# A change to a kernel

A Trainium2 kernel in raw Bass. Each change is traced through the code before it is run; then its result is given, and at the end why.

## The inputs

From the reference program:

~~~python
kernel_name = 'mk_vit_tower_d1_tok_img1024_r4_d8f67f'
~~~

The reference program's inputs, by name, type and shape:

~~~text
x: float32 [16, 3, 96, 96]
L0_tok_W: float32 [256, 768]
L0_tok_b: float32 [256]
L0_tok_class_token: float32 [1, 1, 256]
L0_tok_pos_embedding: float32 [1, 37, 256]
L0_attn_w_q: float32 [256, 256]
L0_attn_w_k: float32 [256, 256]
L0_attn_w_v: float32 [256, 256]
L0_attn_w_o: float32 [256, 256]
L0_attn_rel_emb: float32 [65, 16]
L0_ffn_gate_w: float32 [32, 256]
L0_ffn_gate_bias: float32 [32]
L0_ffn_w_gate: float32 [32, 128, 256]
L0_ffn_w_up: float32 [32, 128, 256]
L0_ffn_w_down: float32 [32, 256, 128]
L0_ffn_sh_gate: float32 [256, 256]
L0_ffn_sh_up: float32 [256, 256]
L0_ffn_sh_down: float32 [256, 256]
~~~

## The kernel

This version passes the check below. Parts that the changes do not touch are left out, as marked.

~~~python
from contextlib import ExitStack
import numpy as np
import concourse.bass as bass
from concourse import mybir
F32 = mybir.dt.float32
F32R = mybir.dt.float32r
ALU = mybir.AluOpType
ACT = mybir.ActivationFunctionType
AX_X = mybir.AxisListType.X
B, L, D = 16, 37, 256
NP = L - 1
T = B * L
KP = 768 // 128
MC = D // 128
HB = B // 2
TH = HB * L
TP = HB * NP
HD = 16
E, INTER = 32, 128
NSH = 2
G, GE, TKG, TOPK = 8, 4, 4, 8
SCALE = 2.5
NEG = -1e18
EPS = 1e-5
IPS = 4
SPH = MC * HB // IPS
NSTEP = 2 * SPH
HPM = 3
MPI = 3
HR = HPM * L
CH = MPI * IPS
PAIR = 2 * L
IW = MPI * HR
DEPTH = 4
WARM_UP, FILL, TAIL_FILL = 4, 18, 5
LAG = 2
ZW = 2 * L - 1
YW = 3 * L - 1
ROW = CH * YW + L
STEP = HR * (ROW + 1)
NE = NSH + E
QD = 5
RING = 4
WE = 3 * 2 * 128
C_BIAS = 0
C_CLS = C_BIAS + MC
C_POS = C_CLS + MC
C_COS = C_POS + MC * L
C_SIN = C_COS + L
C_QM = C_SIN + L
C_OM = C_QM + 8
C_REL = C_OM + 2
C_GW = C_REL + L
C_GB = C_GW + MC * E
C_LOW = C_GB + E
C_EPS = C_LOW + G * G
C_ONE = C_EPS + 1
C_ID = C_ONE + 128
C_ALL = C_ID + 128
def build(nc, emb, cst, rel_v, wattn, wexp, out):
    zd = nc.dram_tensor("rel_scores", (NSTEP, STEP), F32)
    yd = nc.dram_tensor("probs", (NSTEP, STEP), F32)
    cd = nc.dram_tensor("combine", (E, T), F32).ap()
    with ExitStack() as ctx:
        def sem(name):
            return ctx.enter_context(nc.semaphore(name))
        def sb(name, shape, dt=F32, scope=ctx):
            return scope.enter_context(nc.sbuf_tensor(name, shape, dt))
        ps = ctx.enter_context(nc.psum_tensor("ps", [128, 8, 512], F32))
# ... lines 70 to 81 left out
        xlo = sb("xlo", [128, MC, T], F32R)
        attn = ExitStack()
        wat = sb("wat", [128, 4, MC, D], F32, attn)
        qk = sb("qk", [128, 2, MC, TH], F32, attn)
        qksw = sb("qksw", [128, 2, MC, TH], F32, attn)
        qkc = sb("qkc", [128, 2, MC, TH], F32, attn)
        qrot = sb("qrot", [128, MC, TH], F32, attn)
        ke = sb("ke", [128, MC, B, PAIR], F32, attn)
        ve = sb("ve", [PAIR, B, D], F32, attn)
        zb = sb("zb", [HR, DEPTH, CH, ZW], F32, attn)
        sc = sb("sc", [HR, DEPTH, CH, L], F32, attn)
        rl = sb("rl", [HR, DEPTH, CH, L], F32, attn)
        st_mx = sb("st_mx", [HR, CH], F32, attn)
        st_sum = sb("st_sum", [HR, CH], F32, attn)
        st_inv = sb("st_inv", [HR, DEPTH, CH], F32, attn)
        cth = sb("cth", [128, 2, IPS, L], F32, attn)
        ctxT = sb("ctxT", [128, MC, T], F32, attn)
        first = ExitStack()
        vt = sb("vt", [HR, 6, D], F32, first)
        first.close()
        pt = sb("pt", [PAIR, 2, IPS, IW], F32, attn)
        first = ExitStack()
        em = sb("em", [128, KP, D + 2 * TP], F32, first)
        first.close()
        qbd = sb("qbd", [128, MC, HB, IW], F32, attn)
        yb = sb("yb", [HR, DEPTH, CH, YW], F32, attn)
        attn.close()
        cb = sb("cb", [128, RING, T])
# ... lines 110 to 115 left out
        cT = sb("cT", [E, T])
        NT = T // PAIR
# ... lines 118 to 131 left out
        g_cw = sb("g_cw", [PAIR, NT, E])
# ... lines 133 to 145 left out
        sd_ready, rs_ready, xn_ready = sem("sd_ready"), sem("rs_ready"), sem("xn_ready")
# ... lines 147 to 154 left out
        exp_ready, den_ready, inv_ready, prob_ready = sem("exp_ready"), sem("den_ready"), sem("inv_ready"), sem("prob_ready")
# ... lines 156 to 160 left out
        combT_done, combT_ready = sem("combT_done"), sem("combT_ready")
# ... lines 162 to 166 left out
        silu_ready, gu_ready, act_ready = sem("silu_ready"), sem("gu_ready"), sem("act_ready")
        ahi_ready, alo_ready, out_ready = sem("ahi_ready"), sem("alo_ready"), sem("out_ready")
        def half(t):
            return slice(t * TH, (t + 1) * TH)
        def col(a, n):
            return cs[:, a:a + n]
# ... lines 173 to 175 left out
        def where(st):
            t, s, q = st // SPH, (st % SPH) // (HB // IPS), st % (HB // IPS)
            return t, s, t * HB + q * IPS
        QK_BANKS = ((4, 2), (6, 0))
        def score_banks(st):
            return 4 + 2 * (st % 2)
        def rows(dram, width, shift, st):
            return bass.AP(dram, st * STEP, [[L * (ROW + shift), HPM], [ROW, L], [1, CH * width]])
        def shifted_rows(dram, width, shift, st, start):
            return bass.AP(dram, st * STEP + start, [[ROW + shift, HR], [width, CH], [1, L]])
        block = ctx.enter_context(nc.Block())
        @block.sync
        def _(sp):
# ... lines 189 to 197 left out
            def scores_in(st):
                sp.wait_ge(z_out[st], 16)
                if st >= DEPTH:
                    sp.wait_ge(sum_ready, st - DEPTH + 1)
                sp.dma_start(rl[:, st % DEPTH, :, :], shifted_rows(zd, ZW, -1, st, L - 1)).then_inc(z_in[st], 16)
            def probs_out(st):
                sp.wait_ge(prob_ready, st + 1)
                sp.dma_start(rows(yd, YW, 1, st), yb[:, st % DEPTH, :, :].rearrange("p c k -> p (c k)")).then_inc(y_out[st], 16)
            def probs_in(st):
                sp.wait_ge(y_out[st], 16)
                sp.dma_start(yb[:, st % DEPTH, :, YW - L:YW], shifted_rows(yd, YW, 1, st, 0)).then_inc(y_in[st], 16)
            for st in range(DEPTH):
                scores_in(st)
                if st == 2:
                    probs_out(0)
            sp.wait_ge(v_copied, 6)
            for r in range(3):
                n = (B - r + 2) // 3
                sp.dma_start(ve[0:L, r:B:3, :], vt[r * L:(r + 1) * L, 0:n, :]).then_inc(v_moved, 16)
            probs_out(1)
            probs_in(0)
            for st in range(2, DEPTH):
                probs_out(st)
                probs_in(st - 1)
            for i in range(DEPTH, NSTEP):
                scores_in(i)
                if i != DEPTH + 1:
                    probs_in(i - 1 if i == DEPTH else i - 2)
                if i > DEPTH:
                    probs_out(i - 1)
            probs_in(NSTEP - 2)
            probs_out(NSTEP - 1)
            probs_in(NSTEP - 1)
            def weights(n, slot):
                sp.wait_ge(whi_ready, n - RING + 1)
                sp.wait_ge(wlo_ready, n - RING + 1)
                sp.dma_start(wst[:, slot, :], wexp[n] if type(n) is int else
                             wexp[bass.ds(n, 1)].rearrange("o p w -> (o p) w")).then_inc(wt_in[slot], 16)
            def combine(n, slot):
                sp.wait_ge(act_ready, 2 * (n - RING) + 3)
                row = cd[n - NSH:n - NSH + 1, :] if type(n) is int else cd[bass.ds(n - NSH, 1), :]
                sp.dma_start(cb[:, slot, :], row.broadcast_to([128, T])).then_inc(cb_in[slot], 16)
            weights(RING, 0)
            sp.wait_ge(combT_ready, 2)
            sp.dma_start(cd, cT[:, :]).then_inc(comb_out, 16)
            sp.wait_ge(comb_out, 16)
            for n in range(NSH + 1, RING):
# ... lines 245 to 253 left out
            for t in range(2):
                sp.wait_ge(out_ready, MC * (t + 1))
                sp.dma_start(out.rearrange("m p t -> p m t")[:, :, half(t)], oT[:, :, half(t)]).then_inc(out_done, 16)
            sp.wait_ge(out_done, 32)
        @block.tensor
        def _(pe):
            def mean(t, bank):
                for m in range(MC):
                    mm = nc.tensor.matmul(ps[:, bank, 0:TH], mean_w, hT[:, m, half(t)],
                                          start=(m == 0), stop=(m == MC - 1))
                mm.then_inc(mean_done, 1)
            def variance(k, t, bank):
                pe.wait_ge(sq_ready, 2 * k + t + 1)
                for m in range(MC):
                    mm = nc.tensor.matmul(ps[:, bank, 0:TH], mean_w, xn[:, m, half(t)],
                                          start=(m == 0), stop=(m == MC - 1))
                mm.then_inc(var_done, 1)
            def query_key(t, mat):
                bank = QK_BANKS[t][mat]
                for s in range(MC):
                    for m in range(MC):
                        mm = nc.tensor.matmul(ps[:, bank + s, 0:TH],
                                              wat[:, mat, m, s * 128:(s + 1) * 128], dT[:, m, half(t)],
                                              start=(m == 0), stop=(m == MC - 1))
                mm.then_inc(qk_done, 1)
            def keep_clock(count, bank):
                for _ in range(count):
                    nc.tensor.matmul(ps[:, bank, 0:256], idle[:, 0:128], idle[:, :], start=True, stop=True)
            def embed(t, arrived, chunks):
                for c in chunks:
                    pe.wait_ge(arrived[c], 16)
                    for m in range(MC):
                        mm = nc.tensor.matmul(ps[:, 4 + 2 * t + m, 0:TP], em[:, c, m * 128:(m + 1) * 128],
                                              em[:, c, D + t * TP:D + (t + 1) * TP],
                                              start=(c == 0), stop=(c == KP - 1))
                        if c == KP - 1:
                            mm.then_inc(proj_done, 1)
            pe.wait_ge(idle_ready, 1)
            keep_clock(WARM_UP, 0)
# ... lines 293 to 299 left out
            pe.wait_ge(d_ready, 1)
            query_key(0, 0)
            variance(0, 0, 0)
            pe.wait_ge(wat_in[1], 16)
            query_key(0, 1)
            embed(1, em2_in, range(4, KP))
            pe.wait_ge(h_ready, 3 * MC)
            mean(1, 1)
            pe.wait_ge(d_ready, 2)
            query_key(1, 0)
            variance(0, 1, 1)
            pe.wait_ge(sd_ready, 2)
            query_key(1, 1)
            def values():
                pe.wait_ge(wat_in[2], 16)
                pe.wait_ge(xn_ready, 2)
                pe.wait_ge(qk_ready, 4)
                for i in range(6):
                    n = min(HR, T - i * HR)
                    for m in range(MC):
                        mm = nc.tensor.matmul(ps[0:n, i // 2, (i % 2) * D:(i % 2 + 1) * D],
                                              xn[:, m, i * HR:i * HR + n], wat[:, 2, m, :],
                                              start=(m == 0), stop=(m == MC - 1))
                    if i % 2:
                        mm.then_inc(v_done, 1)
            def scores_wait(st):
                t, s, b0 = where(st)
                if st == 0:
                    pe.wait_ge(ke_rel, MC)
                    pe.wait_ge(qk_ready, 1)
                    pe.wait_ge(qbd_zero, 1)
                if st == 1:
                    pe.wait_ge(qk_ready, 3)
                if st % SPH == 0:
                    pe.wait_ge(krot_ready, t + 1)
                if st % (HB // IPS) == 0:
                    pe.wait_ge(qbd_dve, QD * (MC * t + s + 1))
                    pe.wait_ge(qbd_act, (8 - QD) * (MC * t + s + 1))
                if st >= 2:
                    pe.wait_ge(score_copied, 2 * (st - 1))
            def scores_image(st, i):
                    t, s, b0 = where(st)
                    for m in range(MPI):
                        c = i * MPI + m
                        mm = nc.tensor.matmul(
                            ps[0:HR, score_banks(st) + c // 6, (c % 6) * PAIR:(c % 6 + 1) * PAIR],
                            qbd[:, s, b0 % HB + i, m * HR:(m + 1) * HR], ke[:, s, b0 + i, :],
                            start=True, stop=True)
                    if i == IPS - 1:
                        mm.then_inc(score_done, 1)
            def turn_wait(st):
                pe.wait_ge(y_in[st], 16)
                if st == 0:
                    pe.wait_ge(v_copied, 6)
            def turn_image(st, i):
                    u = st * IPS + i
                    if u >= 2:
                        pe.wait_ge(pt_odd if u % 2 else pt_even, u // 2)
                    for m in range(MPI):
                        mm = nc.tensor.transpose(ps[0:PAIR, u % 2, m * HR:(m + 1) * HR],
                                                 yb[:, st % DEPTH, i * MPI + m, L - 1:YW], ident[0:HR, 0:HR])
                    mm.then_inc(tr_done, 1)
            def context_wait(st):
                pe.wait_ge(pt_even, 2 * (st + 1))
                pe.wait_ge(pt_odd, 2 * (st + 1))
                if st == 0:
                    pe.wait_ge(relv_in, 16)
                    pe.wait_ge(v_moved, 48)
                if st >= 2:
                    pe.wait_ge(ctx_ready, st - 1)
            def context_image(st, i):
                    t, s, b0 = where(st)
                    for j in range(4):
                        mm = nc.tensor.matmul(ps[32 * j:32 * j + 32, 2 + st % 2, i * PAIR:(i + 1) * PAIR],
                                              ve[:, b0 + i, s * 128 + 32 * j:s * 128 + 32 * j + 32],
                                              pt[:, st % 2, i, j * PAIR:(j + 1) * PAIR], start=True, stop=True)
                    if i == IPS - 1:
                        mm.then_inc(ctx_done, 1)
            def project(t, bank):
                pe.wait_ge(ctx_ready, SPH * (t + 1))
                pe.wait_ge(wat_in[3], 16)
                for m in range(MC):
                    for s in range(MC):
                        mm = nc.tensor.matmul(ps[:, bank + m, 0:TH], wat[:, 3, s, m * 128:(m + 1) * 128],
                                              ctxT[:, s, half(t)], start=(s == 0), stop=(s == MC - 1))
                    mm.then_inc(wo_done, 1)
            for st in range(DEPTH):
                scores_wait(st)
                for k in range(IPS):
                    scores_image(st, k)
            values()
            keep_clock(FILL, 3)
            for st in range(DEPTH, NSTEP):
                scores_wait(st)
                turn_wait(st - DEPTH)
                if st > DEPTH:
                    context_wait(st - DEPTH - 1)
                for k in range(IPS):
                    turn_image(st - DEPTH, k)
                    scores_image(st, k)
                    if st > DEPTH:
                        context_image(st - DEPTH - 1, k)
            for st in range(NSTEP - DEPTH, NSTEP + 1):
                context_wait(st - 1)
                for k in range(IPS):
                    context_image(st - 1, k)
                if st == SPH:
                    pe.wait_ge(score_copied, 2 * (NSTEP - 1))
                    project(0, 4)
                if st == SPH + 1:
                    pe.wait_ge(score_copied, 2 * NSTEP)
                    pe.wait_ge(h2_ready, MC)
                    mean(0, 6)
                if st == SPH + 2:
                    variance(1, 0, 7)
                if SPH + 1 <= st < NSTEP:
                    keep_clock(TAIL_FILL, 5)
                if st < NSTEP:
                    turn_wait(st)
                    for k in range(IPS):
                        turn_image(st, k)
            def gate_up(n, slot, t, pair, pair_free):
                if t == 0:
                    pe.wait_ge(whi_ready, n + 1)
                    pe.wait_ge(wlo_ready, n + 1)
                if pair_free is not None:
                    pe.wait_ge(gu_ready, pair_free)
                for mat, done in ((0, gate_done), (1, up_done)):
                    k = 0
                    for m in range(MC):
                        a = (2 * mat + m) * 128
                        for w, x in ((whi, xhi), (whi, xlo), (wlo, xhi)):
                            mm = nc.tensor.matmul(ps[:, 2 * pair + mat, 0:TH], w[:, slot, a:a + 128],
                                                  x[:, m, half(t)], start=(k == 0), stop=(k == 3 * MC - 1))
                            k += 1
                    mm.then_inc(done, 1)
            def down(u, slot, r, t, start=False, stop=False):
                pe.wait_ge(ahi_ready, u + 1)
                pe.wait_ge(alo_ready, u + 1)
                for m in range(MC):
                    a = (4 + m) * 128
                    for k, (w, x) in enumerate(((whi, ahi), (whi, alo), (wlo, ahi))):
                        mm = nc.tensor.matmul(ps[:, 4 + 2 * t + m, 0:TH], w[:, slot, a:a + 128], x[:, r, :],
                                              start=(start and k == 0), stop=(stop and k == 2),
                                              skip_group_check=True)
                mm.then_inc(down_done, 1)
            def logits(t):
                pe.wait_ge(xn_ready, 2 + t + 1)
                for i in range(NT // 2 * t, NT // 2 * (t + 1)):
                    for m in range(MC):
                        mm = nc.tensor.matmul(ps[0:PAIR, 6, i * E:(i + 1) * E], xn[:, m, i * PAIR:(i + 1) * PAIR],
                                              cs[:, C_GW + m * E:C_GW + (m + 1) * E],
                                              start=(m == 0), stop=(m == MC - 1))
                mm.then_inc(logit_done, 1)
            pe.wait_ge(xhi_ready, 1)
            pe.wait_ge(xlo_ready, 1)
# ... lines 456 to 460 left out
            gate_up(1, 1, 0, 1, None)
            pe.wait_ge(sd_ready, 3)
            variance(1, 1, 7)
            pe.wait_ge(d_ready, 4)
            logits(0)
            keep_clock(TAIL_FILL, 4)
            logits(1)
            gate_up(2, 2, 0, 0, 1)
            gate_up(3, 3, 0, 1, 2)
            down(0, 0, 0, 0, start=True)
            down(1, 1, 1, 0)
            pe.wait_ge(xhi_ready, 2)
            pe.wait_ge(xlo_ready, 2)
            gate_up(0, 0, 1, 0, 3)
            gate_up(1, 1, 1, 1, 4)
            pe.wait_ge(sig_ready, 1)
            down(2, 0, 2, 1, start=True)
            gate_up(2, 2, 1, 0, 5)
            down(3, 1, 3, 1)
            gate_up(3, 3, 1, 1, 6)
            pe.wait_ge(comb_ready, 1)
            pe.wait_ge(gu_ready, 7)
            for i in range(NT):
                mm = nc.tensor.transpose(ps[0:E, i // 4, (i % 4) * PAIR:(i % 4 + 1) * PAIR], g_cw[:, i, :],
                                         ident[0:PAIR, 0:PAIR])
            mm.then_inc(combT_done, 1)
            pe.wait_ge(gu_ready, 8)
            pe.wait_ge(combT_ready, 2)
            for t in range(2):
                mm = nc.tensor.matmul(ps[:, 2 + t, 0:TH], ident[0:E, 0:1].broadcast_to([E, 128]), cT[:, half(t)],
                                      start=True, stop=True)
            mm.then_inc(row_done, 1)
            pe.wait_ge(row_ready, 1)
            def expert(n, slot):
                for t in range(2):
                    gate_up(n, slot, t, t, 2 * n + t - 1)
                    down(2 * (n - 2) + t, (slot - 2) % RING, (2 * slot + t) % RING, t)
            with pe.Fori(0, (NE - 2 - RING) // RING) as turn_of_ring:
                n0 = turn_of_ring * RING + RING
                for k in range(RING):
                    expert(n0 + k, k)
            for n in range(NE - 2, NE):
                expert(n, n % RING)
            for n in range(NE - 2, NE):
                for t in range(2):
                    down(2 * n + t, n % RING, (2 * n + t) % RING, t, stop=(n == NE - 1))
        @block.vector
        def _(dve):
            nc.vector.memset(idle[:, :], 0.0).then_inc(idle_ready, 1)
            dve.wait_ge(cst_in, 16)
            for m in range(MC):
                nc.vector.tensor_tensor(hv[:, m, :, 0], col(C_CLS + m, 1).broadcast_to([128, B]),
                                        col(C_POS + m * L, 1).broadcast_to([128, B]), ALU.add).then_inc(h_ready, 1)
            def centre(k, t, bank):
                dve.wait_ge(mean_done, 2 * k + t + 1)
                nc.vector.tensor_tensor(dT[:, :, half(t)], hT[:, :, half(t)],
                                        ps[:, bank, 0:TH].unsqueeze(1).broadcast_to([128, MC, TH]),
                                        ALU.subtract).then_inc(d_ready, 1)
            def deviation(k, t):
                dve.wait_ge(sd_ready, 2 * k + t + 1)
                nc.vector.reciprocal(rs[:, half(t)], sd[:, half(t)]).then_inc(rs_ready, 1)
                dve.wait_ge(rs_ready, 2 * k + t + 1)
            def embed(t):
                for m in range(MC):
                    dve.wait_ge(proj_done, 2 * t + m + 1)
                    nc.vector.scalar_tensor_tensor(
                        out=hv[:, m, t * HB:(t + 1) * HB, 1:L],
                        in0=ps[:, 4 + 2 * t + m, 0:TP].rearrange("p (b n) -> p b n", n=NP),
                        scalar=col(C_BIAS + m, 1),
                        in1=cs[:, C_POS + m * L + 1:C_POS + (m + 1) * L].unsqueeze(1).broadcast_to([128, HB, NP]),
                        op0=ALU.add, op1=ALU.add).then_inc(h_ready, 1)
            embed(0)
            centre(0, 0, 0)
            swap = [i ^ 1 for i in range(32)]
            def divide(t):
                deviation(0, t)
                if t == 1:
                    dve.wait_ge(cos_ready, 1)
                for mat in range(2):
                    dve.wait_ge(qk_done, 2 * t + mat + 1)
                    nc.vector.tensor_tensor(qk[:, mat, :, :], ps[:, QK_BANKS[t][mat]:QK_BANKS[t][mat] + 2, 0:TH],
                                            rs[:, half(t)].unsqueeze(1).broadcast_to([128, MC, TH]),
                                            ALU.mult).then_inc(qk_ready, 1)
                dve.wait_ge(qk_ready, 2 * t + 2)
                nc.vector.stream_shuffle(qksw[:, :, :, :], qk[:, :, :, :], swap).then_inc(shuf_ready, 1)
            def sine(t):
                dve.wait_ge(shuf_ready, t + 1)
                v = qksw[:, :, :, :].rearrange("p a s (b n) -> p (a s b) n", n=L)
                nc.vector.tensor_tensor(v, v, col(C_SIN, L).unsqueeze(1).broadcast_to([128, 4 * HB, L]),
                                        ALU.mult).then_inc(sin_ready, 1)
            def rotated(t):
                dve.wait_ge(sin_ready, t + 1)
                dve.wait_ge(cos_ready, t + 1)
                if t == 1:
                    dve.wait_ge(qbd_act, (8 - QD) * MC)
                nc.vector.tensor_tensor(qrot[:, :, :], qksw[:, 0, :, :], qkc[:, 0, :, :],
                                        ALU.add).then_inc(qrot_ready, 1)
                nc.vector.tensor_tensor(ke[:, :, t * HB:(t + 1) * HB, 0:L],
                                        qksw[:, 1, :, :].rearrange("p s (b n) -> p s b n", n=L),
                                        qkc[:, 1, :, :].rearrange("p s (b n) -> p s b n", n=L),
                                        ALU.add).then_inc(krot_ready, 1)
            def block_diagonal(t, s):
                dve.wait_ge(qrot_ready, t + 1)
                if t == 1:
                    dve.wait_ge(score_done, 2 * (s + 1))
                for h in range(QD):
                    nc.vector.tensor_scalar(qbd[:, s, :, h * L:(h + 1) * L],
                                            qrot[:, s, :].rearrange("p (b n) -> p b n", n=L),
                                            col(C_QM + h, 1), None, ALU.mult).then_inc(qbd_dve, 1)
            divide(0)
            embed(1)
            sine(0)
            centre(0, 1, 1)
            rotated(0)
            block_diagonal(0, 0)
            divide(1)
            block_diagonal(0, 1)
            sine(1)
            rotated(1)
            def softmax_top(st):
                x = sc[:, st % DEPTH, :, :]
                dve.wait_ge(z_in[st], 16)
                dve.wait_ge(score_copied, 2 * (st + 1))
                nc.vector.tensor_tensor(x, x, rl[:, st % DEPTH, :, :], ALU.add).then_inc(sum_ready, 1)
                dve.wait_ge(sum_ready, st + 1)
                nc.vector.tensor_reduce(st_mx[:, :], x, AX_X, ALU.max).then_inc(max_ready, 1)
                dve.wait_ge(max_ready, st + 1)
                nc.vector.tensor_tensor(x, x, st_mx[:, :].unsqueeze(2).broadcast_to([HR, CH, L]),
                                        ALU.subtract).then_inc(shift_ready, 1)
            def softmax_bottom(st):
                dve.wait_ge(exp_ready, st + 1)
                nc.vector.tensor_reduce(st_sum[:, :], sc[:, st % DEPTH, :, :], AX_X, ALU.add).then_inc(den_ready, 1)
                dve.wait_ge(den_ready, st + 1)
                if st >= DEPTH:
                    dve.wait_ge(prob_ready, st - DEPTH + 1)
                nc.vector.reciprocal(st_inv[:, st % DEPTH, :], st_sum[:, :]).then_inc(inv_ready, 1)
            def turn_copy(st, i):
                u = st * IPS + i
                dve.wait_ge(tr_done, u + 1)
                if st == 0:
                    dve.wait_ge(v_moved, 48)
                if st >= 2:
                    dve.wait_ge(ctx_done, st - 1)
                nc.vector.tensor_copy(pt[:, st % 2, i, :], ps[0:PAIR, u % 2, 0:IW]).then_inc(pt_odd, 1)
            def context_add(st):
                t, s, b0 = where(st)
                dve.wait_ge(ctx_half, st + 1)
                nc.vector.scalar_tensor_tensor(
                    out=ctxT[:, s, b0 * L:(b0 + IPS) * L].rearrange("p (i q) -> p i q", q=L),
                    in0=ps[:, 2 + st % 2, 0:IPS * PAIR].rearrange("p (i k) -> p i k", k=PAIR)[:, :, L:PAIR],
                    scalar=col(C_OM + 1, 1), in1=cth[:, st % 2, :, :],
                    op0=ALU.mult, op1=ALU.add).then_inc(ctx_ready, 1)
            def residual(t, bank):
                for m in range(MC):
                    dve.wait_ge(wo_done, 2 * t + m + 1)
                    nc.vector.tensor_tensor(hT[:, m, half(t)], hT[:, m, half(t)], ps[:, bank + m, 0:TH],
                                            ALU.add).then_inc(h2_ready, 1)
            def normalise(t):
                deviation(1, t)
                nc.vector.tensor_tensor(xn[:, :, half(t)], dT[:, :, half(t)],
                                        rs[:, half(t)].unsqueeze(1).broadcast_to([128, MC, TH]),
                                        ALU.mult).then_inc(xn_ready, 1)
            def split_x(t):
                dve.wait_ge(xhi_ready, t + 1)
                nc.vector.tensor_tensor(xlo[:, :, half(t)], xn[:, :, half(t)],
                                        xhi[:, :, half(t)].bitcast(F32), ALU.subtract).then_inc(xlo_ready, 1)
            def split_low(n, slot, slot_free=None):
                dve.wait_ge(whi_ready, n + 1)
                if slot_free is not None:
                    dve.wait_ge(down_done, slot_free)
                nc.vector.tensor_tensor(wlo[:, slot, :], wst[:, slot, :], whi[:, slot, :].bitcast(F32),
                                        ALU.subtract).then_inc(wlo_ready, 1)
            for s in range(MC):
                block_diagonal(1, s)
            for st in range(DEPTH):
                softmax_top(st)
                softmax_bottom(st)
            for i in range(DEPTH, NSTEP):
                turn_copy(i - DEPTH, 1)
                if i >= DEPTH + LAG:
                    softmax_top(i - LAG)
                turn_copy(i - DEPTH, 3)
                if i >= DEPTH + LAG:
                    softmax_bottom(i - LAG)
                if i > DEPTH:
                    context_add(i - DEPTH - 1)
            for st in range(NSTEP - DEPTH, NSTEP + 1):
                if st == SPH + 1:
                    softmax_top(NSTEP - 1)
                context_add(st - 1)
                if st == SPH + 1:
                    softmax_bottom(NSTEP - 1)
                if st == SPH + 2:
                    normalise(0)
                if st < NSTEP:
                    turn_copy(st, 1)
                if st == SPH:
                    softmax_top(NSTEP - 2)
                if st < NSTEP:
                    turn_copy(st, 3)
                if st == SPH:
                    softmax_bottom(NSTEP - 2)
                    residual(0, 4)
                if st == SPH + 1:
                    centre(1, 0, 6)
                if st == SPH + 2:
                    split_x(0)
            def gate_times_up(u, pair, r, ring_free=None):
                dve.wait_ge(silu_ready, u + 1)
                dve.wait_ge(up_done, u + 1)
                if ring_free is not None:
                    dve.wait_ge(act_ready, ring_free)
                nc.vector.tensor_tensor(gu[:, r, :], sg[:, pair, :], ps[:, 2 * pair + 1, 0:TH],
                                        ALU.mult).then_inc(gu_ready, 1)
            def act_low(u, r, ring_free=None):
                dve.wait_ge(ahi_ready, u + 1)
                if ring_free is not None:
                    dve.wait_ge(down_done, ring_free)
                nc.vector.tensor_tensor(alo[:, r, :], ac[:, r, :], ahi[:, r, :].bitcast(F32),
                                        ALU.subtract).then_inc(alo_ready, 1)
            count = [0]
            def routed(ins):
                count[0] += 1
                ins.then_inc(route, 1)
                dve.wait_ge(route, count[0])
# ... lines 686 to 709 left out
            def route_top():
                for i in range(NT):
                    ins = nc.vector.max(g_top[:, i, :], g_mk[:, i, :])
                routed(ins)
                for i in range(NT):
                    ins = nc.vector.match_replace(g_rep[:, i, :], g_top[:, i, :], g_mk[:, i, :], -3e38)
                routed(ins)
            def route_weights():
                routed(nc.vector.tensor_tensor(g_sel[:, :, :], g_rep[:, :, :], g_mk[:, :, :], ALU.not_equal))
                routed(nc.vector.tensor_tensor(g_w[:, :, :], g_s[:, :, :], g_sel[:, :, :], ALU.mult))
                routed(nc.vector.tensor_reduce(g_sum[:, :], g_w[:, :, :], AX_X, ALU.add))
                routed(nc.vector.tensor_scalar(g_sum[:, :], g_sum[:, :], 1e-20, None, ALU.add))
                routed(nc.vector.reciprocal(g_inv[:, :], g_sum[:, :]))
                routed(nc.vector.tensor_scalar(g_inv[:, :], g_inv[:, :], SCALE, None, ALU.mult))
                nc.vector.tensor_tensor(g_cw[:, :, :], g_w[:, :, :],
                                        g_inv[:, :].unsqueeze(2).broadcast_to([PAIR, NT, E]),
                                        ALU.mult).then_inc(comb_ready, 1)
# ... lines 727 to 732 left out
            route_groups()
            act_low(0, 0)
            act_low(1, 1)
            gate_times_up(2, 0, 2)
            gate_times_up(3, 1, 3)
            route_masked()
            gate_times_up(4, 0, 0, 1)
            route_top()
            gate_times_up(5, 1, 1, 2)
            route_weights()
            act_low(2, 2)
            gate_times_up(6, 0, 0, 3)
            act_low(3, 3)
            gate_times_up(7, 1, 1, 4)
            split_low(RING, 0, 4)
            for t in range(2):
                act_low(2 * NSH + t, t, t + 1)
            def expert(n, slot, last):
                if not last:
                    split_low(n + 1, (slot + 1) % RING, 2 * (n + 1 - RING) + 2)
                for t in range(2):
                    u = 2 * n + t
                    gate_times_up(u, t, (2 * slot + t) % RING, u - 1)
                    act_low(u - 2, (2 * slot + 2 + t) % RING, u - 2 - RING + 1)
            with dve.Fori(0, (NE - 2 - RING) // RING) as turn_of_ring:
                n0 = turn_of_ring * RING + RING
# ... lines 759 to 765 left out
            for t in range(2):
                dve.wait_ge(down_done, 2 * NE - 1 + t)
                for m in range(MC):
                    nc.vector.tensor_tensor(oT[:, m, half(t)], hT[:, m, half(t)], ps[:, 4 + 2 * t + m, 0:TH],
                                            ALU.add).then_inc(out_ready, 1)
        @block.scalar
        def _(act):
# ... lines 773 to 777 left out
            act.dma_start(ve[L:PAIR, :, :], rel_v.unsqueeze(1).broadcast_to([L, B, D])).then_inc(relv_in, 16)
            def squares(k, t):
                act.wait_ge(d_ready, 2 * k + t + 1)
                nc.scalar.activation(xn[:, :, half(t)], dT[:, :, half(t)], ACT.Square).then_inc(sq_ready, 1)
            def root(k, t, bank):
                act.wait_ge(var_done, 2 * k + t + 1)
                nc.scalar.activation(sd[:, half(t)], ps[:, bank, 0:TH], ACT.Sqrt,
                                     bias=col(C_EPS, 1)).then_inc(sd_ready, 1)
            def load_table(k, function):
                nc.scalar.activation(warm[:, k:k + 1], col(C_EPS, 1), function).then_inc(warm_done, 1)
            act.wait_ge(cst_in, 16)
            load_table(0, ACT.Sqrt)
            for t in range(2):
                squares(0, t)
                root(0, t, t)
            load_table(1, ACT.Exp)
            def block_diagonal(t, s):
                act.wait_ge(qrot_ready, t + 1)
                if t == 1:
                    act.wait_ge(score_done, 2 * (s + 1))
                for h in range(QD, 8):
                    nc.scalar.activation(qbd[:, s, :, h * L:(h + 1) * L],
                                         qrot[:, s, :].rearrange("p (b n) -> p b n", n=L), ACT.Copy,
                                         scale=col(C_QM + h, 1)).then_inc(qbd_act, 1)
            def copy_scores(st):
                act.wait_ge(score_done, st + 1)
                if st >= DEPTH:
                    act.wait_ge(prob_ready, st - DEPTH + 1)
                    act.wait_ge(z_out[st - DEPTH], 16)
                src = ps[0:HR, score_banks(st):score_banks(st) + 2, 0:6 * PAIR].rearrange(
                    "p a (c k) -> p a c k", k=PAIR)
                for dst, k in ((zb, L), (sc, 0)):
                    nc.scalar.copy(dst[:, st % DEPTH, :, 0:L].rearrange("p (a c) k -> p a c k", a=2),
                                   src[:, :, :, k:k + L]).then_inc(score_copied, 1)
                    if dst is zb:
                        if st == 0:
                            act.wait_ge(zmask_ready, 1)
                        act.wait_ge(score_copied, 2 * st + 1)
                        act.dma_start(rows(zd, ZW, -1, st),
                                      zb[:, st % DEPTH, :, :].rearrange("p c k -> p (c k)")).then_inc(z_out[st], 16)
            def exponent(st):
                act.wait_ge(shift_ready, st + 1)
                nc.scalar.activation(sc[:, st % DEPTH, :, :], sc[:, st % DEPTH, :, :], ACT.Exp).then_inc(exp_ready, 1)
            def turn_copy(st, i):
                u = st * IPS + i
                act.wait_ge(tr_done, u + 1)
                if st == 0:
                    act.wait_ge(v_moved, 48)
                if st >= 2:
                    act.wait_ge(ctx_done, st - 1)
                nc.scalar.copy(pt[:, st % 2, i, :], ps[0:PAIR, u % 2, 0:IW]).then_inc(pt_even, 1)
            def context_half(st):
                act.wait_ge(ctx_done, st + 1)
                if st >= 2:
                    act.wait_ge(ctx_ready, st - 1)
                nc.scalar.activation(cth[:, st % 2, :, :],
                                     ps[:, 2 + st % 2, 0:IPS * PAIR].rearrange(
                                         "p (i k) -> p i k", k=PAIR)[:, :, 0:L],
                                     ACT.Copy, scale=col(C_OM, 1)).then_inc(ctx_half, 1)
            def split_x(t):
                act.wait_ge(xn_ready, 2 + t + 1)
                nc.scalar.copy(xhi[:, :, half(t)], xn[:, :, half(t)]).then_inc(xhi_ready, 1)
            def split_high(n, slot, slot_free=None):
                act.wait_ge(wt_in[slot], 4 * (n - slot) + 16)
                if slot_free is not None:
                    act.wait_ge(down_done, slot_free)
                nc.scalar.copy(whi[:, slot, :], wst[:, slot, :]).then_inc(whi_ready, 1)
            for s in range(MC):
                block_diagonal(0, s)
            for st in range(DEPTH):
                copy_scores(st)
                if st % 2:
                    block_diagonal(1, st // 2)
            for st in range(2):
                exponent(st)
            for k in range(6):
                n = min(HR, T - k * HR)
                act.wait_ge(v_done, k // 2 + 1)
                nc.scalar.copy(vt[0:n, k, :], ps[0:n, k // 2, (k % 2) * D:(k % 2 + 1) * D]).then_inc(v_copied, 1)
            for st in range(2, DEPTH):
                exponent(st)
            for n in range(RING):
                split_high(n, n)
            for i in range(DEPTH, NSTEP):
                turn_copy(i - DEPTH, 0)
                if i >= DEPTH + LAG:
                    exponent(i - LAG)
                turn_copy(i - DEPTH, 2)
                copy_scores(i)
                if i > DEPTH:
                    context_half(i - DEPTH - 1)
            for st in range(NSTEP - DEPTH, NSTEP + 1):
                context_half(st - 1)
                if st == SPH + 1:
                    exponent(NSTEP - 1)
                if st == SPH + 2:
                    root(1, 0, 7)
                if st < NSTEP:
                    turn_copy(st, 0)
                if st == SPH:
                    exponent(NSTEP - 2)
                if st < NSTEP:
                    turn_copy(st, 2)
                if st == SPH + 1:
                    squares(1, 0)
                    load_table(2, ACT.Sqrt)
                if st == SPH + 2:
                    split_x(0)
            def silu(u, pair, sg_free=None):
                act.wait_ge(gate_done, u + 1)
                if sg_free is not None:
                    act.wait_ge(gu_ready, sg_free)
                nc.scalar.activation(sg[:, pair, :], ps[:, 2 * pair, 0:TH], ACT.Silu).then_inc(silu_ready, 1)
            def act_high(u, r, ring_free=None):
                act.wait_ge(act_ready, u + 1)
                if ring_free is not None:
                    act.wait_ge(down_done, ring_free)
                nc.scalar.copy(ahi[:, r, :], ac[:, r, :]).then_inc(ahi_ready, 1)
            squares(1, 1)
            root(1, 1, 7)
            silu(0, 0)
            silu(1, 1)
            load_table(3, ACT.Sigmoid)
            split_x(1)
            act.wait_ge(logit_done, 2)
            nc.scalar.activation(g_s[:, :, :].rearrange("p t e -> p (t e)"), ps[0:PAIR, 6, 0:NT * E],
                                 ACT.Sigmoid).then_inc(sig_ready, 1)
            act_high(0, 0)
            act_high(1, 1)
            silu(2, 0, 1)
            silu(3, 1, 2)
            silu(4, 0, 3)
            silu(5, 1, 4)
            act_high(2, 2)
            silu(6, 0, 5)
            act_high(3, 3)
            silu(7, 1, 6)
            act.wait_ge(combT_done, 1)
            for i in range(2):
                nc.scalar.copy(cT[:, half(i)], ps[0:E, i, 0:TH]).then_inc(combT_ready, 1)
            act.wait_ge(row_done, 1)
            nc.scalar.copy(cb[:, NSH, :].rearrange("p (t n) -> p t n", t=2), ps[:, 2:4, 0:TH]).then_inc(row_ready, 1)
            split_high(RING, 0, 4)
            for t in range(2):
                act_high(2 * NSH + t, t, t + 1)
            def expert(n, slot, last):
                if not last:
                    split_high(n + 1, (slot + 1) % RING, 2 * (n + 1 - RING) + 2)
                for t in range(2):
                    u = 2 * n + t
                    silu(u, t, u - 1)
                    act_high(u - 2, (2 * slot + 2 + t) % RING, u - 2 - RING + 1)
            with act.Fori(0, (NE - 2 - RING) // RING) as turn_of_ring:
                n0 = turn_of_ring * RING + RING
# ... lines 932 to 939 left out
        def _(pool):
# ... lines 941 to 948 left out
            def cosine(t):
                pool.wait_ge(qk_ready, 2 * t + 2)
                if t == 1:
                    pool.wait_ge(krot_ready, 1)
                nc.gpsimd.tensor_tensor(
                    qkc[:, :, :, :].rearrange("p a s (b n) -> p (a s b) n", n=L),
                    qk[:, :, :, :].rearrange("p a s (b n) -> p (a s b) n", n=L),
                    col(C_COS, L).unsqueeze(1).broadcast_to([128, 4 * HB, L]), ALU.mult).then_inc(cos_ready, 1)
# ... lines 957 to 965 left out
            def probabilities(st):
                pool.wait_ge(inv_ready, st + 1)
                if st >= DEPTH:
                    pool.wait_ge(tr_done, IPS * (st - DEPTH + 1))
                nc.gpsimd.tensor_tensor(yb[:, st % DEPTH, :, L - 1:2 * L - 1], sc[:, st % DEPTH, :, :],
                                        st_inv[:, st % DEPTH, :].unsqueeze(2).broadcast_to([HR, CH, L]),
                                        ALU.mult).then_inc(prob_ready, 1)
# ... lines 973 to 983 left out
            pool.wait_ge(ones_ready, NSH)
            def weigh(u, r, slot, t, ring_free=None, made=None, place=None):
                made = u if made is None else made
                pool.wait_ge(gu_ready, made + 1)
                if ring_free is not None:
                    pool.wait_ge(ahi_ready, ring_free)
                    pool.wait_ge(alo_ready, ring_free)
                nc.gpsimd.tensor_tensor(ac[:, r, :], gu[:, r if place is None else place, :], cb[:, slot, half(t)],
                                        ALU.mult).then_inc(act_ready, 1)
# ... lines 993 to 1027 left out
def kernel(x, L0_tok_W, L0_tok_b, L0_tok_class_token, L0_tok_pos_embedding, L0_attn_w_q, L0_attn_w_k, L0_attn_w_v,
# ... lines 1029 to 1033 left out
    P = 16
# ... lines 1035 to 1039 left out
    rel_v = np.ascontiguousarray(np.tile(rel, (1, D // HD)))
    cos, sin, heads, pair, low = tables()
    def cols(v):
        return v.reshape(-1, MC, 128).transpose(2, 1, 0).reshape(128, -1)
    const = np.ascontiguousarray(np.concatenate([
        cols(a(L0_tok_b)), cols(a(L0_tok_class_token)), cols(a(L0_tok_pos_embedding)[0]), cos, sin,
        heads, pair, np.tile(rel.T, (128 // HD, 1)), cols(a(L0_ffn_gate_w)),
        np.broadcast_to(a(L0_ffn_gate_bias), (128, E)), low, np.full((128, 1), EPS), np.full((128, 128), 1 / D),
        np.eye(128)], axis=1), dtype=np.float32)
    wattn = np.ascontiguousarray(np.stack([a(w).T.reshape(MC, 128, D).transpose(1, 0, 2) for w in
                                           (L0_attn_w_q, L0_attn_w_k, L0_attn_w_v, L0_attn_w_o)], axis=1))
    def side(w):
        return w.reshape(-1, INTER, MC, 128).transpose(0, 3, 2, 1).reshape(-1, 128, D)
# ... lines 1053 to 1059 left out
    aps = [nc.dram_tensor(n, v.shape, F32, kind="ExternalInput").ap() for n, v in arrays.items()]
    aps.append(nc.dram_tensor("out", (MC, 128, T), F32, kind="ExternalOutput").ap())
# ... lines 1062 to 1065 left out
~~~

## The check

Each version is built for the chip and then run in the instruction-level simulator with its race detector on. The run must end, and the outputs must be finite and agree with the reference within bounds. A version can fail by a data race, a semaphore race, a deadlock, NaN or inf, wrong values, a read of memory that it has not written, or a refusal by the build. The simulator fills memory that was never written with NaN and refuses most reads of bytes that still belong to an earlier tile.

## Change 1, to the kernel above

~~~diff
--- before.py
+++ after.py
@@ -214,11 +214,9 @@
             for r in range(3):
                 n = (B - r + 2) // 3
                 sp.dma_start(ve[0:L, r:B:3, :], vt[r * L:(r + 1) * L, 0:n, :]).then_inc(v_moved, 16)
-            probs_out(1)
-            probs_in(0)
-            for st in range(2, DEPTH):
+            for st in range(1, DEPTH):
+                probs_in(st - 1)
                 probs_out(st)
-                probs_in(st - 1)
             for i in range(DEPTH, NSTEP):
                 scores_in(i)
                 if i != DEPTH + 1:
@@ -308,8 +306,6 @@
             pe.wait_ge(d_ready, 2)
             query_key(1, 0)
             variance(0, 1, 1)
-            pe.wait_ge(sd_ready, 2)
-            query_key(1, 1)
             def values():
                 pe.wait_ge(wat_in[2], 16)
                 pe.wait_ge(xn_ready, 2)
@@ -387,6 +383,9 @@
                 scores_wait(st)
                 for k in range(IPS):
                     scores_image(st, k)
+                if st == 0:
+                    pe.wait_ge(sd_ready, 2)
+                    query_key(1, 1)
             values()
             keep_clock(FILL, 3)
             for st in range(DEPTH, NSTEP):
@@ -405,6 +404,7 @@
                     context_image(st - 1, k)
                 if st == SPH:
                     pe.wait_ge(score_copied, 2 * (NSTEP - 1))
+                    keep_clock(TAIL_FILL, 4)
                     project(0, 4)
                 if st == SPH + 1:
                     pe.wait_ge(score_copied, 2 * NSTEP)
@@ -476,21 +476,20 @@
             pe.wait_ge(sig_ready, 1)
             down(2, 0, 2, 1, start=True)
             gate_up(2, 2, 1, 0, 5)
-            down(3, 1, 3, 1)
-            gate_up(3, 3, 1, 1, 6)
             pe.wait_ge(comb_ready, 1)
-            pe.wait_ge(gu_ready, 7)
+            pe.wait_ge(gu_ready, 6)
             for i in range(NT):
-                mm = nc.tensor.transpose(ps[0:E, i // 4, (i % 4) * PAIR:(i % 4 + 1) * PAIR], g_cw[:, i, :],
+                mm = nc.tensor.transpose(ps[0:E, 2 + i // 4, (i % 4) * PAIR:(i % 4 + 1) * PAIR], g_cw[:, i, :],
                                          ident[0:PAIR, 0:PAIR])
             mm.then_inc(combT_done, 1)
-            pe.wait_ge(gu_ready, 8)
+            down(3, 1, 3, 1)
             pe.wait_ge(combT_ready, 2)
             for t in range(2):
                 mm = nc.tensor.matmul(ps[:, 2 + t, 0:TH], ident[0:E, 0:1].broadcast_to([E, 128]), cT[:, half(t)],
                                       start=True, stop=True)
             mm.then_inc(row_done, 1)
             pe.wait_ge(row_ready, 1)
+            gate_up(3, 3, 1, 1, None)
             def expert(n, slot):
                 for t in range(2):
                     gate_up(n, slot, t, t, 2 * n + t - 1)
@@ -541,6 +540,7 @@
                     nc.vector.tensor_tensor(qk[:, mat, :, :], ps[:, QK_BANKS[t][mat]:QK_BANKS[t][mat] + 2, 0:TH],
                                             rs[:, half(t)].unsqueeze(1).broadcast_to([128, MC, TH]),
                                             ALU.mult).then_inc(qk_ready, 1)
+            def shuffle(t):
                 dve.wait_ge(qk_ready, 2 * t + 2)
                 nc.vector.stream_shuffle(qksw[:, :, :, :], qk[:, :, :, :], swap).then_inc(shuf_ready, 1)
             def sine(t):
@@ -569,12 +569,14 @@
                                             col(C_QM + h, 1), None, ALU.mult).then_inc(qbd_dve, 1)
             divide(0)
             embed(1)
+            shuffle(0)
+            centre(0, 1, 1)
             sine(0)
-            centre(0, 1, 1)
             rotated(0)
             block_diagonal(0, 0)
             divide(1)
             block_diagonal(0, 1)
+            shuffle(1)
             sine(1)
             rotated(1)
             def softmax_top(st):
@@ -632,9 +634,11 @@
                                         ALU.subtract).then_inc(wlo_ready, 1)
             for s in range(MC):
                 block_diagonal(1, s)
-            for st in range(DEPTH):
+            softmax_top(0)
+            for st in range(1, DEPTH):
                 softmax_top(st)
-                softmax_bottom(st)
+                softmax_bottom(st - 1)
+            softmax_bottom(DEPTH - 1)
             for i in range(DEPTH, NSTEP):
                 turn_copy(i - DEPTH, 1)
                 if i >= DEPTH + LAG:
@@ -652,14 +656,13 @@
                     softmax_bottom(NSTEP - 1)
                 if st == SPH + 2:
                     normalise(0)
+                if st == SPH:
+                    softmax_top(NSTEP - 2)
+                    softmax_bottom(NSTEP - 2)
                 if st < NSTEP:
                     turn_copy(st, 1)
-                if st == SPH:
-                    softmax_top(NSTEP - 2)
-                if st < NSTEP:
                     turn_copy(st, 3)
                 if st == SPH:
-                    softmax_bottom(NSTEP - 2)
                     residual(0, 4)
                 if st == SPH + 1:
                     centre(1, 0, 6)
@@ -739,10 +742,10 @@
             gate_times_up(4, 0, 0, 1)
             route_top()
             gate_times_up(5, 1, 1, 2)
+            act_low(2, 2)
             route_weights()
-            act_low(2, 2)
+            act_low(3, 3)
             gate_times_up(6, 0, 0, 3)
-            act_low(3, 3)
             gate_times_up(7, 1, 1, 4)
             split_low(RING, 0, 4)
             for t in range(2):
@@ -787,10 +790,9 @@
                 nc.scalar.activation(warm[:, k:k + 1], col(C_EPS, 1), function).then_inc(warm_done, 1)
             act.wait_ge(cst_in, 16)
             load_table(0, ACT.Sqrt)
-            for t in range(2):
-                squares(0, t)
-                root(0, t, t)
-            load_table(1, ACT.Exp)
+            squares(0, 0)
+            root(0, 0, 0)
+            squares(0, 1)
             def block_diagonal(t, s):
                 act.wait_ge(qrot_ready, t + 1)
                 if t == 1:
@@ -842,19 +844,20 @@
                 if slot_free is not None:
                     act.wait_ge(down_done, slot_free)
                 nc.scalar.copy(whi[:, slot, :], wst[:, slot, :]).then_inc(whi_ready, 1)
-            for s in range(MC):
-                block_diagonal(0, s)
+            block_diagonal(0, 0)
+            root(0, 1, 1)
+            load_table(1, ACT.Exp)
+            block_diagonal(0, 1)
             for st in range(DEPTH):
                 copy_scores(st)
                 if st % 2:
                     block_diagonal(1, st // 2)
-            for st in range(2):
-                exponent(st)
+            exponent(0)
             for k in range(6):
                 n = min(HR, T - k * HR)
                 act.wait_ge(v_done, k // 2 + 1)
                 nc.scalar.copy(vt[0:n, k, :], ps[0:n, k // 2, (k % 2) * D:(k % 2 + 1) * D]).then_inc(v_copied, 1)
-            for st in range(2, DEPTH):
+            for st in range(1, DEPTH):
                 exponent(st)
             for n in range(RING):
                 split_high(n, n)
@@ -872,11 +875,10 @@
                     exponent(NSTEP - 1)
                 if st == SPH + 2:
                     root(1, 0, 7)
-                if st < NSTEP:
-                    turn_copy(st, 0)
                 if st == SPH:
                     exponent(NSTEP - 2)
                 if st < NSTEP:
+                    turn_copy(st, 0)
                     turn_copy(st, 2)
                 if st == SPH + 1:
                     squares(1, 0)
@@ -909,14 +911,14 @@
             silu(4, 0, 3)
             silu(5, 1, 4)
             act_high(2, 2)
+            act_high(3, 3)
             silu(6, 0, 5)
-            act_high(3, 3)
-            silu(7, 1, 6)
             act.wait_ge(combT_done, 1)
             for i in range(2):
-                nc.scalar.copy(cT[:, half(i)], ps[0:E, i, 0:TH]).then_inc(combT_ready, 1)
+                nc.scalar.copy(cT[:, half(i)], ps[0:E, 2 + i, 0:TH]).then_inc(combT_ready, 1)
             act.wait_ge(row_done, 1)
             nc.scalar.copy(cb[:, NSH, :].rearrange("p (t n) -> p t n", t=2), ps[:, 2:4, 0:TH]).then_inc(row_ready, 1)
+            silu(7, 1, 6)
             split_high(RING, 0, 4)
             for t in range(2):
                 act_high(2 * NSH + t, t, t + 1)
~~~

### Trace

1. The hunks, in the diff's order.
- Sync: `probs_in(st - 1)` now comes before `probs_out(st)` for st 1..3 (`yb`, `yd`, `y_out`, `y_in`).
- PE: `query_key(1, 1)` (banks 0, 1) and its `sd_ready` wait move behind the scores of step 0 (banks 4, 5).
- PE tail: `keep_clock(TAIL_FILL, 4)` is added before `project(0, 4)`.
- PE experts: the combine transposes go to banks 2, 3 under `gu_ready` 6. `down(3,1,3,1)` follows them, and `gate_up(3,3,1,1,None)` follows `row_ready`.
- DVE head: the shuffle is split out of `divide` and placed later; `centre(0,1,1)` comes before `sine(0)`.
- DVE softmax: steps 0..3 are skewed (`st_mx`, `st_sum`). In the tail, softmax 6 comes before the turn copies of step 4.
- DVE routing: `act_low(2,2)` moves before `route_weights`, and `act_low(3,3)` before `gate_times_up(6)`.
- ACT: `root(0,1,1)` comes after `block_diagonal(0,0)`; `exponent(1)` comes after the v copies; `exponent(6)` comes before `turn_copy(4,0)`; `act_high(3,3)` comes before `silu(6)`; `silu(7)` comes after the row copy; cT is read from banks 2, 3.

2. Sync order. The queue is now: scores_in 0, 1, 2, probs_out(0), scores_in(3), the v moves, in(0), out(1), in(1), out(2), in(2), out(3), then scores_in(4), in(3). Each `probs_in(st)` waits `y_out[st]` 16, and the matching out is always earlier. `probs_out(1)` waits `prob_ready` 2, which needs `exponent(1)`. ACT runs that after the six v copies, and those need only PE `values()`. Besides the weight load `wat_in[2]`, `values()` waits `xn_ready` 2 and `qk_ready` 4, neither of which comes from sync. No cycle closes here.

3. PE head. Does `query_key(1,1)` starve anything? It now follows `scores_wait(0)`: `ke_rel` 2, `qbd_zero` 1, `krot_ready` 1, `qbd_dve` 5, `qbd_act` 3, `qk_ready` 1. DVE reaches rotated(0) and block_diagonal(0,0) before `divide(1)`. ACT issues block_diagonal(0,0) before `root(0,1,1)`. So `sd_ready` 2 follows, then `qk_done` 4, then `qk_ready` 4. `variance(0,1,1)` needs `sq_ready` 2, and `squares(0,1)` still stands before the ACT block diagonal, waiting only `d_ready` 2 from centre(0,1,1). That centre needs `mean_done` 2, and PE issues `mean(1,1)` after `h_ready` 6, which embed(1) supplies earlier on DVE.

4. Banks in the head. Banks 0 and 1 held the variances; `sd_ready` 2 means both roots have read them. Step 0 scores use 4, 5, guarded by `qk_ready` 1. Step 1 uses 6, 7 and still waits `qk_ready` 3. `values()` writes banks 0..2 behind `qk_ready` 4. `query_key(1,0)` writes 6, 7 after `d_ready` 2, and embed(1) read those banks before that centre. Each bank has its wait.

5. The later shuffle. `qk` for t=1 overwrites bytes read by shuffle(0) and cosine(0). `sine(0)` waited `shuf_ready` 1, and `divide(1)` waits `cos_ready` 1. shuffle(1) overwrites `qksw`, read by rotated(0). Its `qk_ready` 4 wait is met by DVE instructions behind rotated(0) on the same in-order queue. rotated(1) overwrites `qrot` after `qbd_act` 6. ACT's block_diagonal(0,1) stands before `copy_scores(0)`, so that count arrives. `em` shares bytes with `qbd`, but `embed(1)` waits `proj_done` 4 before any `qrot_ready`.

6. The skewed softmax. DVE order: top0, top1, bottom0, top2, bottom1, top3, bottom2, bottom3. Liveness: bottom0 needs exponent(0), which follows copy_scores(3), and that needs only scores. `scores_in(3)` stands behind `probs_out(0)`, which needs bottom0; top3 stands after bottom0. No cycle.

7. Single buffers under the skew. Can top1 overwrite `st_mx` while subtract 0 reads it? The reduce waits `sum_ready` 2, given by an add issued after subtract 0. For `st_sum`, bottom2 and bottom3 are now adjacent: `reciprocal(st_inv[...], st_sum)` of step 2, then `wait_ge(exp_ready, 4)` and the reduce writing `st_sum`. `exp_ready` 4 derives from subtract 3, which precedes reciprocal 2, so it does not order the pair. Only the DVE queue does. The Trainium skill calls ACT and DVE queues strict FIFO and says the next DVE op does not start until the pipe empties, while warning that a same-engine read after write is unsafe. This pair is a write after a read: the reciprocal must take its inputs before it drains. The hazard that warning names is therefore absent, though this remains the barest pair in the change. `inv_ready` and `exp_ready` counts stay single-engine sequences.

8. The tail at st=4. DVE runs context_add(3), top6, bottom6, then turn_copy(4,1). top6 needs `z_in[6]`; on sync, `scores_in(6)` stands behind `probs_out(4)`, which needs `prob_ready` 5 from softmax 4 in the main loop at i=6. bottom6 waits `prob_ready` 3. ACT runs context_half(3), then exponent(6) on `shift_ready` 7, then the turn copies. PE needs none of softmax 6 to reach step 4's first two images, and softmax 6 needs no step 4 image. The new `keep_clock` writes bank 4 after `score_copied` 14, meaning step 6 has left banks 4, 5. `project` then starts with `start=True`.

9. Combine in banks 2, 3. Pair 1 is used by u=1, 3, 5, 7. `gu_ready` 6 means u=5's gate and up banks have been read. Each bank takes 4 × 74 = 296 columns, equal to TH, and ACT reads `ps[0:E, 2 + i, 0:TH]`. While ACT copies, PE runs `down(3,1,3,1)` into banks 6, 7. The row matmuls wait `combT_ready` 2; `gate_up(3,3,1,1)` waits `row_ready` 1. With None it loses only `gu_ready` 6, already waited. Pair 0 keeps u=6 in banks 0, 1 until expert 4 waits `gu_ready` 7.

10. Liveness of that part. Activations 2 and 3 belong to experts 0 and 1 at t=1, that is gu 4 and 5, by the slots of `down(2,0,2,1)` and `down(3,1,3,1)`. act_high(3,3) needs gu 5, whose silu(5) precedes it. act_low(2,2) after gate_times_up(5) feeds down(2). act_low(3,3) follows route_weights; down(3) follows the transposes, which need `comb_ready`. silu(6) has `gate_done` 7 from gate_up(2,2,1,0) before the transposes. silu(7) stands after the row copy, where gate_up(3) is released. gate_times_up(7) waits `silu_ready` 8. The Pool weigh calls, route_groups and route_masked are left out.

11. Weight slots. `split_high(RING, 0, 4)` rewrites slot 0 at `down_done` 4; its last users, gate_up(0,0,1) and down(2), are issued no later than down(3). Slot 3, used by the moved gate_up(3), is rewritten only for n=7 at `down_done` 8, which PE issues after it.

12. Weighing. No cycle, bank overlap or lost wait appears in the printed lines. The riskiest new access is the `st_sum` write of bottom3 behind reciprocal 2, closed by DVE's in-order queue and drain. The unseen Pool lines are the remaining doubt. The forecast is a pass; if it fails, a race report on `st_sum` is the likeliest form.

Verdict before the run: it passes the check (chance of passing: 80 in 100).

### Result

The version failed with a data race.

~~~text
RaceCondition: Single-core race (core 0)
WRITE(st_sum) without proper synchronization with prior op READ(st_sum) which is DVE instruction #61, but this WRITE is only synchronized with DVE instructions through #60.
Prior Instruction I-1449 : DVE Reciprocal wait:S[den_ready]>=3 out=[dt.float32@st_inv_set+24:[[48, 111], [1, 12]]] in=[dt.float32@st_sum_set:[[12, 111], [1, 12]]]  update:S[inv_ready]++1
Current Instruction I-1451 : DVE TensorReduce wait:S[exp_ready]>=4 out=[dt.float32@st_sum_set:[[12, 111], [1, 12]]] in=[dt.float32@sc_set+1332:[[1776, 111], [37, 12], [1, 37]]] op=AluOpType.add axis=AxisListType.X  update:S[den_ready]++1
~~~

## Trying a fix

Step 7 found this pair: `Reciprocal` of step 2 (DVE #61) reads `st_sum`, and the reduce of `softmax_bottom(3)`, waiting only `exp_ready` 4, overwrites it. Queue order does not count. The reduce must wait for `inv_ready` 3; the other printed bottoms have a later softmax add between.

~~~diff
--- before.py
+++ after.py
@@ -592,4 +592,6 @@
             def softmax_bottom(st):
                 dve.wait_ge(exp_ready, st + 1)
+                if st > 0:
+                    dve.wait_ge(inv_ready, st)
                 nc.vector.tensor_reduce(st_sum[:, :], sc[:, st % DEPTH, :, :], AX_X, ALU.add).then_inc(den_ready, 1)
                 dve.wait_ge(den_ready, st + 1)
~~~

Each `softmax_bottom(st)` issues one reciprocal in step order, so `inv_ready` of st is the completion of the previous reader of `st_sum`. That reciprocal stands earlier on the same queue and depends on nothing after the new wait, so no cycle arises. No count changes. The remaining risk is a second fault that the first one hid, in the combine reordering or in the left-out Pool lines. Chance of passing: 84 in 100.

The patched version passed the check.

The pass confirms that the `inv_ready` wait orders the `st_sum` rewrite behind reciprocal 2, and that the rest of change 1 holds in the check; the patched version was not run on a chip. The wait binds at step 3 and is redundant at the other steps. It gives up any overlap of reduce 3 with the end of reciprocal 2. "must wait for `inv_ready` 3" is too strong: the order before the change, with `softmax_top(3)` between bottoms 2 and 3, would also give the cover.

## Why change 1 failed

The deciding rule comes from the message: for the check, queue order alone does not order a write after a read between two DVE instructions. Before the change, every `softmax_bottom` had a `softmax_top` in front of it. Its wait on `sum_ready`, for an add issued after the previous reciprocal, covered that reciprocal's read.

On a chip, harm is unlikely (not run). The skill calls DVE strict FIFO, its measured hazard is read after write, and each sum needs 37 inputs before its write, behind a 12-element read. It states no rule for write after read, so this is inference.

The trace in hindsight. Step 7 found the exact pair and showed that `exp_ready` 4 does not order it, then closed it with "Only the DVE queue does" and "The hazard that warning names is therefore absent". It assumed that the race detector accepts queue order for a write after a read. It also took the drain as absolute, though the skill says that a next op that is not held starts earlier, and calls the drain no visibility fence.

The printed code pointed the other way. It waits `rs_ready`, `den_ready` and `max_ready` on its own engine for reads after writes, so it does not rest on queue order there, and step 7 itself cleared the rewrite of `st_mx` by a wait on its own engine, on `sum_ready` 2. The same test applied to `st_sum` finds no wait that covers reciprocal 2 before the reduce of bottom 3, the one place where change 1 left two bottoms adjacent.

Step 12 named the right buffer but called the access closed, said that no lost wait appears, and left only the unseen Pool lines as the doubt; the missing wait was in the printed lines. Steps 8 to 11 hold on recount for the printed lines, and the patched version passed with their hunks in place.

To carry over. To carry over: when a software-pipelined loop is skewed over a single-buffered scratch tile, check every place where the order changed, the last iterations above all: to pass the check, every rewrite by a compute instruction needs a wait before it that covers the previous read, or an instruction ordered after that read, even when both are on the same DVE queue, where an explicit drain between them serves too.
